# Context layer, top-2 expert layer, attention, then top-4 expert layer

A Trainium2 kernel in Tile, and a series of changes to it. Each change is traced through the code, then its result is given.

The residual stays in SBUF as `xres`, 16 tiles of 128 tokens by 256, while each layer adds its result to it. Both expert layers route tokens into a DRAM table, run it in slots of 128 rows with the expert's weights taken at a run-time offset, and scatter results to a second DRAM table that a combine loop adds back. Attention runs per batch over four head groups and two query blocks, with nine key tiles each (eight from the sequence, one from the context), and a run-time `tc.If` computes the row maxima when a bound is too large. Python generators held in `Chain` objects interleave projection, weight preparation and output work with the attention loop. Tile generates the semaphores, and the slots of pool tags order the reuse of buffers.

## The inputs

The reference program's inputs, by name, type and shape:

~~~text
x: float32 [2, 1024, 256]
ctx_2048: float32 [2, 77, 512]
mask_BxS2_if0: int32 [2, 77]
g_xattn: float32 [2]
g_ffn: float32 [2]
L0_xattn_W_in: float32 [256, 256]
L0_xattn_b_in: float32 [256]
L0_xattn_g_res: float32 [256]
L0_xattn_g_init: float32 [512]
L0_ffn_Wr: float32 [256, 8]
L0_ffn_br: float32 [8]
L0_ffn_W1: float32 [8, 256, 1024]
L0_ffn_b1: float32 [8, 1024]
L0_ffn_W2: float32 [8, 1024, 256]
L0_ffn_b2: float32 [8, 256]
L1_xattn_w_qkv: float32 [768, 256]
L1_xattn_w_proj: float32 [256, 256]
L1_xattn_b_proj: float32 [256]
L1_ffn_gate_w: float32 [32, 256]
L1_ffn_w1: float32 [32, 256, 192]
L1_ffn_w3: float32 [32, 256, 192]
L1_ffn_w2: float32 [32, 192, 256]
L1_ffn_e_bias: float32 [32]
~~~

## The kernel

This version passes the check below. Parts that the changes do not touch are left out, as marked.

~~~python
import math
from contextlib import ExitStack
import numpy as np
import concourse.bacc as bacc
import concourse.bass as bass
import concourse.tile as tile
from concourse import bass_utils, mybir
from concourse.bass import ds
F32 = mybir.dt.float32
F16 = mybir.dt.float16
BF16 = mybir.dt.bfloat16
I32 = mybir.dt.int32
AF = mybir.ActivationFunctionType
ALU = mybir.AluOpType
AX = mybir.AxisListType
PSUM = bass.MemoryType.PSUM
DRAM = bass.MemoryType.DRAM
P = 128
D = 256
S = 1024
T = 2048
NT = T // P
NC2 = 77
REG = 2048
def row_words(k):
    return D + 3 * k
E0, K0, H0 = 8, 2, 1024
E1, K1, I1 = 32, 4, 192
W1N = 8 * I1 + 3 * D
POOL_LO = tuple((e, n) for e in range(2) for n in range(2))
PREP = ((0, 1), (2, 3), (4, 5))
STEPS = (1, 4, 6, 8, 10)
NEXT = {1: 4, 2: 5, 3: 6}
WAHEAD = 18
LATE = {1: (6,), 3: (7,)}
STAGE = (4, 5, 6, 7, 5, 6, 7, None)
NS0 = (T * K0 + E0 * (P - 1)) // P
NS1 = (T * K1 + E1 * (P - 1)) // P
BIG = float(1 << 18)
EPS = 1e-5
NH, HD = 16, 16
NKT = S // P + 1
VW = 17
CLIM = 800.0
KR, KW = 99, 100
ORDER = (((0, 0), (0, 1), (1, 0), (1, 1), (2, 0), (2, 1), (3, 0), (3, 1)),
         ((0, 0), (0, 1), (1, 0), (1, 1), (2, 0), (3, 0), (3, 1), (2, 1)))
C_ID, C_US, C_ONE, C_LTI, C_LMT = 0, 128, 256, 384, 512
C_J = C_LMT + NC2
C_P = C_J + 96
C_E = C_P + 1
C_EC = C_E + 32
C_BLK = C_EC + 1
C_N = C_BLK + 8
Q_WIN, Q_GR, Q_BIN, Q_GI, Q_BR, Q_G4, Q_EB, Q_BP, Q_WR, Q_GW, Q_B1, Q_N = (
    0, 512, 514, 770, 1026, 1034, 1038, 1070, 1326, 1342, 1406, 1470)
def make_consts():
# ... lines 58 to 76 left out
    return c
def drain(g):
    for _ in g:
        pass
class Chain:
    def __init__(self, gens):
        self.gens = list(gens)
    def add(self, g):
        self.gens.append(g)
    def step(self):
        while self.gens:
            try:
                next(self.gens[0])
                return True
            except StopIteration:
                self.gens.pop(0)
        return False
    def rest(self):
        while self.step():
            pass
class Prog:
    def __init__(self, nc, tc, io, stop=None):
        self.nc, self.tc, self.io, self.stop = nc, tc, io, stop
    def rsqrt(self, pool, v, n):
        nc = self.nc
        y = pool.tile([P, n], F32, tag="nr_y", name="nr_y")
        t = pool.tile([P, n], I32, tag="nr_t", name="nr_t")
        a = pool.tile([P, n], F32, tag="nr_a", name="nr_a")
# ... lines 105 to 111 left out
    def stats(self, pool, xs, mul, add):
        nc = self.nc
        n = len(xs)
        mv = pool.tile([P, n, 2], F32, tag="ln_mv", name="ln_mv")
        v = pool.tile([P, n], F32, tag="ln_v", name="ln_v")
        for i, x in enumerate(xs):
            st = pool.tile([P, 6], F32, tag="ln_st", name="ln_st")
            nc.vector.bn_stats(st[:], x)
            nc.vector.bn_aggr(mv[:, i, :], st[:])
        nc.vector.tensor_scalar(v[:], mv[:, :, 1], mul, add, ALU.mult, ALU.add)
        return mv, self.rsqrt(pool, v[:], n)
    def scale_of(self, pool, tot, n):
        nc = self.nc
        t = pool.tile([P, n], I32, tag="sc_t", name="sc_t")
        u = pool.tile([P, 2, n], I32, tag="sc_u", name="sc_u")
        sv = pool.tile([P, 2, n], I32, tag="sc_s", name="sc_s")
        f = pool.tile([P, n], F32, tag="sc_f", name="sc_f")
# ... lines 129 to 136 left out
    def split3(self, pool, dst, src, shape, r=None):
        nc = self.nc
        if r is None:
            r = pool.tile(shape, F32, tag="s3r", name="s3r")[:]
        nc.vector.tensor_copy(dst[0], src)
        nc.vector.tensor_tensor(r, src, dst[0], ALU.subtract)
        nc.vector.tensor_copy(dst[1], r)
        nc.vector.tensor_tensor(dst[2], r, dst[1], ALU.subtract)
    def setup(self, cp):
        nc, io = self.nc, self.io
        self.x = cp.tile([P, NT, D], F32, name="xres")
        xv = io["x"].rearrange("b (i p) d -> p (b i) d", p=P)
        cst = cp.tile([P, C_N], F32, name="cst")
        par = cp.tile([P, Q_N], F32, name="par")
        self.cst, self.par = cst, par
        self.mi = cp.tile([NC2, 2], I32, name="mi")
# ... lines 153 to 161 left out
        idh = cp.tile([P, P], F16, name="idh")
        us16 = cp.tile([P, P], F16, name="us16")
        on16 = cp.tile([P, P], F16, name="on16")
# ... lines 165 to 168 left out
        self.idb = cp.tile([P, P], BF16, name="idb")
        nc.vector.tensor_copy(self.idb[:], self.ident)
        tg = cp.tile([P, 4], F32, name="tg")
        nc.scalar.activation(tg[:], par[:, Q_G4:Q_G4 + 4], AF.Tanh)
        self.tg = tg
    def depool_common(self, cp, wp, pp, big):
# ... lines 175 to 178 left out
        mf = wp.tile([NC2, 2], F32, name="mf")
        nc.vector.tensor_copy(mf[:], self.mi[:])
        pb = pp.tile([NC2, 512], F32, tag="pm", name="pb", bufs=1)
        nc.tensor.matmul(pb[:, 0:2], self.lti[:NC2, :NC2], mf[:], start=True, stop=True)
        bi = wp.tile([NC2, 2], F32, name="bi")
        ng = wp.tile([NC2, 2], F32, name="ng")
# ... lines 185 to 189 left out
        p1 = wp.tile([NC2, 1], F32, name="p1")
# ... lines 191 to 197 left out
        ss = wp.tile([P, 2], F32, name="ss")
# ... lines 199 to 205 left out
    def depool(self, b, C, cp, wp, pp):
# ... lines 207 to 211 left out
        for h in range(2):
            pc = pp.tile([NC2, 512], F32, tag="pth", name="pc", bufs=2)
# ... lines 214 to 217 left out
        oh = cp.tile([NC2, S], BF16, name=f"oh{b}")
# ... lines 219 to 223 left out
        pd = pp.tile([NC2, 512], F32, tag="pm", name="pd", bufs=1)
        nc.tensor.matmul(pd[:, :D], cst[:NC2, C_LMT:C_LMT + NC2], hp, start=True, stop=True)
        nc.vector.scalar_tensor_tensor(hp, pd[:, :D], tg0[:NC2], C["bt"], ALU.mult, ALU.add)
        dep = cp.tile([NC2, 3, D], BF16, name=f"dep{b}")
        self.split3(wp, [dep[:, q, :] for q in range(3)], hp, [NC2, D], C["r3"])
        self.dep.append(dep)
    def shift_scale(self, pool, mv, r, n, tag):
        nb = pool.tile([P, n], F32, tag=tag, name=tag, bufs=4)
        self.nc.vector.scalar_tensor_tensor(nb[:], mv[:, :, 0], -1.0, r, ALU.mult, ALU.mult)
        return nb
    def layer0_stats(self, tiles, wp):
        nc = self.nc
        mv, r = self.stats(wp, [self.x[:, i, :] for i in tiles], 1.0 + EPS, EPS * EPS)
        rt = wp.tile([P, len(tiles)], F32, tag="rt", name="rt", bufs=4)
        nc.vector.tensor_scalar(rt[:], r[:], self.tg[:, 0:1], None, ALU.mult)
        return self.shift_scale(wp, mv, rt[:], len(tiles), "nb0"), rt
    def layer0(self, i, nb, rt, j, wp, pp):
        nc = self.nc
        xn = wp.tile([P, D], F32, tag="xn", name="xn", bufs=2)
        nc.scalar.activation(xn[:], self.x[:, i, :], AF.Identity, bias=nb[:, j:j + 1], scale=rt[:, j:j + 1])
        pt = pp.tile([P, 2, P], F32, tag="pt", name="pt", bufs=2)
        for k in range(2):
            nc.tensor.transpose(pt[:, k, :], xn[:, P * k:P * k + P], self.ident)
        xt = wp.tile([P, 2, P], F32, tag="xt", name="xt", bufs=2)
        nc.scalar.copy(xt[:], pt[:])
        py = pp.tile([P, D], F32, tag="py", name="py")
# ... lines 250 to 255 left out
    def router(self, g, R, wp, pp):
        nc, tc = self.nc, self.tc
        E, K = R["E"], R["K"]
# ... lines 259 to 261 left out
        L = wp.tile([P, 4, E], F32, tag="L", name="L")
        nb = self.shift_scale(wp, mv, r[:], 4, "nb2") if R["act"] else None
        for j, i in enumerate(tiles):
            xn = wp.tile([P, D], F32, tag="xn2", name="xn2", bufs=R["nxn"])
# ... lines 266 to 269 left out
            pl = R["pay"].tile([P, row_words(K)], I32, tag=R["name"] + "pay", name="pay", bufs=R["npay"])
# ... lines 271 to 274 left out
            pt = pp.tile([P, 4, P], F16, tag=R["tags"][0], name="pth", bufs=R["tags"][2])
            for q in range(4):
                nc.tensor.transpose(pt[:, q, :], ph[:, P * q:P * q + P], self.idh[:])
            xt = wp.tile([P, 4, P], F16, tag="xth", name="xth", bufs=2)
            nc.scalar.copy(xt[:], pt[:])
            pg = pp.tile([P, 3, E], F32, tag=R["tags"][1], name="pg", bufs=R["tags"][3])
# ... lines 281 to 287 left out
        else:
            val = wp.tile([P, 4, E], F32, tag="val", name="val", bufs=R.get("one", 2))
# ... lines 290 to 292 left out
            sel = wp.tile([P, 4, E], F32, tag="sel", name="sel", bufs=R.get("one", 2))
            nc.vector.tensor_tensor(sel[:], val[:], R["bias"][:, None, :].to_broadcast([P, 4, E]), ALU.add)
        m8 = wp.tile([P, 4, 8], F32, tag="m8", name="m8")
        for j in range(4):
            nc.vector.max(m8[:, j, :], sel[:, j, :])
        if R["kind"] == "softmax":
            val = wp.tile([P, 4, E], F32, tag="val", name="val", bufs=R.get("one", 2))
# ... lines 300 to 302 left out
        rep = wp.tile([P, 4, E], F32, tag="rep", name="rep")
        for j in range(4):
            nc.vector.match_replace(rep[:, j, :], m8[:, j, :], sel[:, j, :], -3.0e38)
        mk = R["mk"].tile([P, 4, E], F16, tag="mk", name="mk")
        nc.vector.tensor_scalar(mk[:], rep[:], -2.9e38, None, ALU.is_lt)
        yield
        w = R["mk"].tile([P, 4, E], F32, tag="w", name="w", bufs=4 if R["kind"] == "softmax" else 2)
        sm = wp.tile([P, 4], F32, tag="sm", name="sm")
# ... lines 311 to 316 left out
        pr = pp.tile([P, 4, E], F32, tag=R["tags"][1], name="pr", bufs=R["tags"][3])
# ... lines 318 to 323 left out
        pv = wp.tile([P, 4, E], F32, tag="pv", name="pv")
        nc.vector.tensor_tensor(pv[:], R["noff"][:, None, :].to_broadcast([P, 4, E]), pr[:], ALU.subtract)
        nc.vector.tensor_tensor(pv[:], pv[:], mk[:], ALU.mult)
        cs = R["mk"].tile([P, E], F16, tag="cum", name="cum")
# ... lines 328 to 333 left out
        v8 = wp.tile([P, 4, 8], F32, tag="v8", name="v8")
        for j in range(4):
            nc.vector.max(v8[:, j, :], pv[:, j, :])
        ix = R["mk"].tile([P, 4, K], I32, tag="ix", name="ix")
        nc.vector.tensor_scalar(ix[:], v8[:, :, 0:K], -1.0, BIG, ALU.mult, ALU.add)
        eq = wp.tile([P, 4, K, E], F32, tag="eq", name="eq", bufs=R.get("one", 2))
# ... lines 340 to 342 left out
        wk = wp.tile([P, 4, 3, K], F32, tag="wk", name="wk")
# ... lines 344 to 360 left out
    def slot_rows(self, j, R, xg, wp, sc):
        nc = self.nc
        K = R["K"]
        rec = xg[:, D:].bitcast(F32).rearrange("p (a k) -> p a k", a=3)
        eq = wp.tile([P, K], F32, tag="sr_eq", name="sr_eq")
        t = wp.tile([P, 2, K], F32, tag="sr_t", name="sr_t")
        wd = wp.tile([P, 2], F32, tag="sr_wd", name="sr_wd", bufs=3)
        ix = wp.tile([P, 1], I32, tag="ixs", name="ixs", bufs=3)
# ... lines 369 to 374 left out
    def prefill(self, R, zt, e=None):
        E = R["E"]
        n = row_words(R["K"])
        v = R["xd"][0:(E + 1) * REG, :].rearrange("(e r) c -> r e c", r=REG)
        e0, e1 = (0, E + 1) if e is None else (e, e + 1)
        self.nc.sync.dma_start(v[0:P, e0:e1], zt[:, None, 0:n].to_broadcast([P, e1 - e0, n]))
    def tables(self, R, cp, wp, pp):
        nc, cst = self.nc, self.cst
        E, NS = R["E"], R["NS"]
        J = cst[:, C_J:C_J + NS]
        cf = wp.tile([P, E], F32, tag="t_cf", name="t_cf")
        nc.vector.tensor_copy(cf[:], R["cum"][:])
        pn = pp.tile([P, 4], F32, tag=R["tags"][1], name="pn", bufs=R["tags"][3])
        nc.tensor.matmul(pn[:E, 0:1], cf[:], self.ones[:, 0:1], start=True, stop=True)
        n = wp.tile([P, 1], F32, tag="t_n", name="t_n")
        ti = wp.tile([P, 1], I32, tag="t_ti", name="t_ti")
        tf = wp.tile([P, 1], F32, tag="t_tf", name="t_tf")
# ... lines 392 to 395 left out
        pe = pp.tile([P, 4], F32, tag=R["tags"][1], name="pe", bufs=R["tags"][3])
        nc.tensor.matmul(pe[:E, 0:1], self.lti[:E, :E], tf[:E], start=True, stop=True)
        te = wp.tile([P, 2], F32, tag="t_te", name="t_te")
        nc.vector.tensor_copy(te[:E, 0:1], pe[:E, 0:1])
        nc.vector.tensor_tensor(te[:E, 1:2], te[:E, 0:1], tf[:E], ALU.subtract)
        oh = wp.tile([P, NS], F32, tag="t_oh", name="t_oh")
        o2 = wp.tile([P, NS], F32, tag="t_o2", name="t_o2")
# ... lines 403 to 405 left out
        lh = wp.tile([P, 4, P], F32, tag="t_lh", name="t_lh")
# ... lines 407 to 411 left out
        ps = pp.tile([P, 4, NS], F32, tag=R["tags"][1], name="ps", bufs=R["tags"][3])
        for q in range(4):
            nc.tensor.matmul(ps[:, q, :], lh[:E, q, :], oh[:E], start=True, stop=True)
        v = wp.tile([P, 4, NS], F32, tag="t_v", name="t_v")
        nc.vector.tensor_copy(v[:], ps[:])
        A, B, N, U = (v[:, q, :] for q in range(4))
        t128 = wp.tile([P, NS], F32, tag="t_t128", name="t_t128")
        w0 = wp.tile([P, NS], F32, tag="t_w0", name="t_w0")
        a = wp.tile([P, NS], F32, tag="t_a", name="t_a")
# ... lines 421 to 427 left out
        row = cp.tile([P, NS], I32, name=R["name"] + "row")
        nc.vector.tensor_copy(row[:], a[:])
        rowp = cp.tile([P, NS], F32, name=R["name"] + "rowp")
        nc.vector.tensor_scalar(rowp[:], a[:], self.pcol, None, ALU.add)
        ex = cp.tile([P, NS], I32, name=R["name"] + "ex")
        nc.vector.tensor_scalar(a[:], A, R["wmul"] / REG, None, ALU.mult)
        nc.vector.tensor_copy(ex[:], a[:])
        lo = wp.tile([P, NS], F32, tag="t_lo", name="t_lo")
        hi = wp.tile([P, NS], F32, tag="t_hi", name="t_hi")
# ... lines 437 to 441 left out
        tr = cp.tile([P, NS], F32, name=R["name"] + "tr")
# ... lines 443 to 447 left out
        for n, t in enumerate(R.get("vals", ())):
            pt = pp.tile([E, P], F32, tag=R["tags"][1], name="pt_v", bufs=R["tags"][3])
            nc.tensor.transpose(pt[:], t[:], self.ident)
            tt = wp.tile([E, P], F32, tag="t_tt", name="t_tt", bufs=2)
            nc.vector.tensor_copy(tt[:], pt[:])
            pt = pp.tile([P, NS], F32, tag=R["tags"][1], name="pt_w", bufs=R["tags"][3])
            nc.tensor.matmul(pt[:], tt[:], oh[:E], start=True, stop=True)
            o = cp.tile([P, NS], F32, name=R["name"] + f"tab{n}")
            nc.vector.tensor_copy(o[:], pt[:])
            R["tab"].append(o)
    def w0_load(self, e, W, sp):
        nc, io = self.nc, self.io
        for n, w in enumerate((W["w1"], W["w"])):
            if STAGE[e]:
                t = w[:, STAGE[e], :].bitcast(F32)
            else:
                t = sp.tile([P, 2048], F32, tag="wst", name="wst")[:]
            if n == 0:
                nc.sync.dma_start(t.rearrange("p (k h) -> p k h", k=2), io["W1"][e].rearrange("(k p) h -> p k h", p=P))
            else:
                nc.sync.dma_start(t.rearrange("p (c d) -> p c d", c=8), io["W2"][e].rearrange("(c p) d -> p c d", p=P))
            W["wf"][e, n] = t
    def w0_prep(self, es, W, pp, tag="pw", bufs=1):
# ... lines 471 to 473 left out
        ss = W["small"].tile([P, 2, ne], F32, tag="w_ss", name="w_ss")
        for i, e in enumerate(es):
            pt = pp.tile([P, 2, P], F32, tag=tag, name="pt_w", bufs=bufs)
# ... lines 477 to 484 left out
        pt = pp.tile([P, m], F32, tag=tag, name="pt_w2", bufs=bufs)
# ... lines 486 to 513 left out
    def slot0_load(self, j, R, W, wp, pp):
# ... lines 515 to 517 left out
        xg = wp.tile([P, row_words(R["K"])], I32, tag="xg", name="xg", bufs=3)
# ... lines 519 to 523 left out
        for h, (r, copy) in enumerate(((rs, nc.vector.tensor_copy), (ra, nc.scalar.copy))):
            w = wp.tile([P, 4, 512], F16, tag="w1s", name="w1s", bufs=3)
            copy(w[:], wv[:, ds(r * 4096, 4096)].rearrange("p (a c) -> p a c", a=4)[:, :, 512 * h:512 * h + 512])
            w1.append(w)
        pt = pp.tile([P, 4, P], F16, tag="pt", name="pt", bufs=1)
        for q in range(4):
            nc.tensor.transpose(pt[:, q, :], xg[:, 64 * q:64 * q + 64].bitcast(F16), self.idh[:])
        xt = wp.tile([P, 4, P], F16, tag="xt", name="xt", bufs=3)
        nc.scalar.copy(xt[:], pt[:])
        return dict(xg=xg, w1=w1, xt=xt, r=rs)
    def slot0_up(self, j, c, R, W, wp, pp):
# ... lines 535 to 538 left out
        ph = pp.tile([P, 8, P], F32, tag="ph", name="ph", bufs=2)
        hh = wp.tile([P, 8, P], F16, tag="hh", name="hh", bufs=2)
        hl = wp.tile([P, 8, P], F16, tag="hl", name="hl", bufs=2)
        bflat = W["b1"][:, 0:ne, :].rearrange("p e c -> p (e c)")
        for h in range(2):
# ... lines 544 to 552 left out
            tb = wp.tile([P, 4, P], F32, tag="tb", name="tb", bufs=2)
# ... lines 554 to 559 left out
    def slot0_down(self, j, c, R, W, wp, pp):
# ... lines 561 to 565 left out
        py = pp.tile([P, 2, D], F32, tag="py", name="py", bufs=2)
# ... lines 567 to 571 left out
        y = wp.tile([P, D], F32, tag="y", name="y", bufs=2)
# ... lines 573 to 575 left out
    def y_out(self, R, ix, y):
        nc, tc = self.nc, self.tc
        b = nc.gpsimd.indirect_dma_start(out=R["y"][:], out_offset=bass.IndirectOffsetOnAxis(ap=ix[:, 0:1], axis=0),
                                         in_=y[:], in_offset=None)
        if R["ysc"]:
            tc.declare_no_dep(b.ins, group=R["name"] + "y", reason="every row of the results has one writer")
        tc.add_to_no_dep_group(R["name"] + "y", b.ins)
        R["ysc"].append(b)
    def attn_weights(self, cp, tp, last, sp, pp, dp, tag):
        nc, io, par = self.nc, self.io, self.par
        def stage(name):
            return sp.tile([P, 1024], F32, tag="wst", name=name)
# ... lines 588 to 592 left out
        wpj = tp.tile([P, 2, D], F32, name="wproj", bufs=1)
        nc.sync.dma_start(wpj[:], io["w_projT"].rearrange("(k p) n -> p k n", p=P))
        nc.vector.tensor_scalar(wpj[:], wpj[:], self.tg[:, 1:2], None, ALU.mult)
        bp = tp.tile([P, D], F32, name="bproj", bufs=1)
        nc.vector.tensor_scalar(bp[:], par[:, Q_BP:Q_BP + D], self.tg[:, 1:2], None, ALU.mult)
        wf = []
        ss = sp.tile([P, 2], F32, name="wqs", bufs=1)
        hs = sp.tile([P, 2, NH], F32, name="hs", bufs=1)
# ... lines 601 to 608 left out
        pt = pp.tile([P, 512], F32, tag=tag, name="pt_q")
# ... lines 610 to 614 left out
        w = cp.tile([P, 2, 2, 3 * D], F16, name="wqkv16")
# ... lines 616 to 618 left out
        kb = cp.tile([P, NH], F32, name="kb")
# ... lines 620 to 622 left out
        cn = sp.tile([P, NH, 2], F32, name="cn", bufs=1)
        nc.vector.tensor_reduce(cn[:].rearrange("p h b -> p b h"), cs.rearrange("p b (h d) -> p b h d", h=NH),
                                AX.X, ALU.add)
        cm = sp.tile([P, NH], F32, name="cm", bufs=1)
        nc.vector.tensor_reduce(cm[:], cn[:], AX.X, ALU.max)
        ct = pp.tile([NH, P], F32, tag=tag, name="ct")
        nc.tensor.transpose(ct[:], cm[:], self.ident)
        ch = sp.tile([NH, 1], F32, name="ch", bufs=1)
        nc.vector.tensor_reduce(ch[:], ct[:], AX.X, ALU.max)
        dg = sp.tile([NH, NH], F32, name="dg", bufs=1)
        nc.vector.tensor_scalar(dg[:], self.ident[:NH, :NH], ch[:], None, ALU.mult)
        cb = pp.tile([P, 512], F32, tag=tag, name="cb")
        nc.tensor.matmul(cb[:, 0:NH], self.ones[:NH], dg[:], start=True, stop=True)
        nc.vector.tensor_tensor(kb[:], kb[:], cb[:, 0:NH], ALU.max)
        return dict(w=w, inv=si, wpj=wpj, bp=bp, kb=kb, V=[], qkh={}, qT={}, kT={}, o={}, cneg=[], qn=[],
                    qkd=dp.tile([2, 4, P, 8, 2, 64], F32, name="qkd"))
    def attn_setup(self, A, cp):
        nc = self.nc
        cx = cp.tile([P, 2, 2 * D], F32, name="cx1")
        nc.sync.dma_start(cx[:NC2], self.io["ctx"].rearrange("b p d -> p b d"))
        A["cx"] = cx
        for b in range(2):
            V = cp.tile([P, NKT * NH * VW + 16], F32, name=f"vaug{b}")
# ... lines 646 to 651 left out
            A["cneg"].append(cp.tile([P, 8, NH], F32, name=f"cneg{b}"))
            A["qn"].append(cp.tile([P, 8, NH], F32, name=f"qn{b}"))
        qt = cp.tile([P, 8, 4, KW], BF16, name="qsp")
        kt = cp.tile([P, NKT, 4, KW], BF16, name="ksp")
        nc.gpsimd.memset(kt[:, NKT - 1], 0.0)
        nc.gpsimd.memset(kt[:, 0:NKT - 1, :, 96:KR], 1.0)
        nc.gpsimd.memset(kt[:NC2, NKT - 1, :, 96:KR], 1.0)
        A["qsp"], A["ksp"] = qt, kt
    def attn_qkv(self, b, j, mv, r, A, wp, pp):
        nc = self.nc
        xn = wp.tile([P, D], F32, tag="xna", name="xna")
        nc.vector.tensor_scalar(xn[:], self.x[:, 8 * b + j, :], mv[:, j, 0:1], r[:, j:j + 1], ALU.subtract, ALU.mult)
        nc.gpsimd.tensor_tensor(self.x[:, 8 * b + j, :], self.x[:, 8 * b + j, :], A["bp"][:], ALU.add)
        xh = wp.tile([P, 2 * D], F16, tag="xha", name="xha")
# ... lines 666 to 668 left out
        pt = pp.tile([P, 4, P], F16, tag="pa", name="pt_a")
        for q in range(4):
            nc.tensor.transpose(pt[:, q, :], xh[:, P * q:P * q + P], self.idh[:])
        xt = wp.tile([P, 4, P], F16, tag="xta", name="xta")
# ... lines 673 to 675 left out
        if b:
            pq = pp.tile([P, 512], F32, tag="pa", name="pq")
            pv = pp.tile([P, D], F32, tag="pm", name="pv1", bufs=1)
        else:
            t = pp.tile([P, 2, 512], F32, tag="ps", name="pqv")
            pq, pv = t[:, 0, :], t[:, 1, 0:D]
        n = 0
        for k in range(2):
# ... lines 684 to 687 left out
        n = 0
        for k in range(2):
            for s, q in ((0, 0), (0, 1), (1, 0)):
                nc.tensor.matmul(pv[:], xt[:, 2 * q + k, :], w[:, k, s, 512:768], start=(n == 0), stop=(n == 5))
                n += 1
        qe = wp.tile([P, 512], F32, tag="qe", name="qe")
        qk = qe[:]
        vo, vi = A["V"][b][1][:, j, :, 0:HD], pv[:].rearrange("p (h d) -> p h d", h=NH)
        if b:
            nc.vector.tensor_scalar(qk, pq[:], inv, None, ALU.mult)
# ... lines 698 to 701 left out
        sq = wp.tile([P, D], F32, tag="sqa", name="sqa", bufs=1)
# ... lines 703 to 708 left out
    def attn_bound(self, b, A, wp, pp):
        nc = self.nc
        a = wp.tile([P, 8, NH], F32, tag="ba", name="ba", bufs=1)
        t = wp.tile([P, 8, NH], I32, tag="bt", name="bt", bufs=1)
# ... lines 713 to 716 left out
        m = wp.tile([P, 1], F32, tag="bm", name="bm", bufs=1)
        nc.vector.tensor_reduce(m[:], a[:].rearrange("p a b -> p (a b)"), AX.X, ALU.max)
        pt = pp.tile([1, P], F32, tag="pa", name="pt_b")
        nc.tensor.transpose(pt[:], m[:], self.ident)
        f = wp.tile([1, 1], F32, tag="bf", name="bf", bufs=1)
        nc.vector.tensor_reduce(f[:], pt[:], AX.X, ALU.max)
        fl = wp.tile([1, 1], I32, tag="bfl", name="bfl", bufs=2)
        nc.vector.tensor_scalar(fl[:], f[:], CLIM, None, ALU.is_gt)
        return fl
    def attn_split(self, b, hg, side, A, wp, pp, act=False):
        nc = self.nc
        n = 8 + side
        if side == 0:
            sp, dst = A["qsp"], A["qT"][b, hg]
        else:
            sp, dst = A["ksp"], A["kT"][b, hg]
        r = wp.tile([P, 8, 4, HD], F32, tag="sr", name="sr", bufs=1)
        if (b, hg) not in A["qkh"]:
            t = wp.tile([P, 8, 2, 64], F32, tag="qkh", name="qkh")
            nc.sync.dma_start(t[:], A["qkd"][b, hg])
            A["qkh"][b, hg] = t
        src = A["qkh"][b, hg][:, :, side, :].rearrange("p t (h d) -> p t h d", h=4)
        parts = [(sp[:, 0:8], src, r[:])]
        if side:
            rc = wp.tile([P, 1, 4, HD], F32, tag="src", name="src", bufs=1)
            cs = A["cx"][:NC2, b:b + 1, 64 * hg:64 * hg + 64].rearrange("p t (h d) -> p t h d", h=4)
            parts.append((sp[:NC2, 8:9], cs, rc[:NC2]))
        for v, x, rr in parts:
            nc.vector.tensor_copy(v[:, :, :, 0:16], x)
            nc.vector.tensor_tensor(rr, x, v[:, :, :, 0:16], ALU.subtract)
            nc.vector.tensor_copy(v[:, :, :, 16:32], rr)
            if side == 0:
                nc.vector.tensor_tensor(v[:, :, :, 32:48], rr, v[:, :, :, 16:32], ALU.subtract)
                nc.vector.tensor_copy(v[:, :, :, 48:64], v[:, :, :, 0:16])
                nc.vector.tensor_copy(v[:, :, :, 64:80], v[:, :, :, 0:16])
                nc.vector.tensor_copy(v[:, :, :, 80:96], v[:, :, :, 16:32])
            else:
                nc.vector.tensor_tensor(v[:, :, :, 48:64], rr, v[:, :, :, 16:32], ALU.subtract)
                nc.vector.tensor_copy(v[:, :, :, 32:48], v[:, :, :, 0:16])
                nc.vector.tensor_copy(v[:, :, :, 80:96], v[:, :, :, 0:16])
                nc.vector.tensor_copy(v[:, :, :, 64:80], v[:, :, :, 16:32])
        yield
        if side == 0:
            c = A["cneg"][b][:, :, 4 * hg:4 * hg + 4]
            r1 = wp.tile([P, 8, 4], F32, tag="s3c", name="s3c")
            nc.vector.tensor_copy(sp[:, :, :, 96], c)
            nc.vector.tensor_tensor(r1[:], c, sp[:, :, :, 96], ALU.subtract)
            nc.vector.tensor_copy(sp[:, :, :, 97], r1[:])
            nc.vector.tensor_tensor(sp[:, :, :, 98], r1[:], sp[:, :, :, 97], ALU.subtract)
        for t0 in range(0, n, 2):
            m = min(2, n - t0)
            pt = pp.tile([KR, 2, 4, P], BF16, tag="pa", name="pt_h")
            for t in range(m):
                for h in range(4):
                    nc.tensor.transpose(pt[:, t, h, :], sp[:, t0 + t, h, 0:KR], self.idb[:])
            d = dst[:, :, P * t0:P * (t0 + m)].rearrange("p h (t c) -> p t h c", t=m)
            (nc.scalar.copy if act and (t0 // 2) % 2 else nc.vector.tensor_copy)(d, pt[:, 0:m])
            yield
    def attn_tiles(self, b, hg, side, A, ap):
        if side == 0:
            A["qT"][b, hg] = ap.tile([KR, 4, S], BF16, tag="qT", name="qT", bufs=2)
        else:
            A["kT"][b, hg] = ap.tile([KR, 4, NKT * P], BF16, tag="kT", name="kT", bufs=2)
    def attn_max(self, b, A, ap, wp, pp):
        nc = self.nc
        for side in range(2):
            self.attn_tiles(b, 0, side, A, ap)
        for hg in range(4):
            for side in range(2):
                d = A["kT" if side else "qT"]
                d[b, hg] = d[b, 0]
                for _ in self.attn_split(b, hg, side, A, wp, pp):
                    pass
            qT, kT = A["qT"][b, hg], A["kT"][b, hg]
            for t in range(8):
                mx = wp.tile([P, 4, 2], F32, tag="mx", name="mx")
                pc = pp.tile([P, 4, NC2], F32, tag="pm", name="pc_m", bufs=1)
                for h in range(4):
                    q = qT[0:96, h, P * t:P * t + P]
                    ps = pp.tile([P, 2, 512], F32, tag="ps", name="ps_m")
                    for c in range(2):
                        nc.tensor.matmul(ps[:, c, :], q, kT[0:96, h, 512 * c:512 * c + 512], start=True, stop=True)
                    nc.vector.tensor_reduce(mx[:, h, 0:1], ps[:].rearrange("p a b -> p (a b)"), AX.X, ALU.max)
                    nc.tensor.matmul(pc[:, h, :], q, kT[0:96, h, S:S + NC2], start=True, stop=True)
                nc.vector.tensor_reduce(mx[:, :, 1], pc[:], AX.X, ALU.max)
                m = wp.tile([P, 4], F32, tag="mneg", name="mneg")
                nc.vector.tensor_tensor(m[:], mx[:, :, 0], mx[:, :, 1], ALU.max)
                nc.vector.tensor_scalar(A["cneg"][b][:, t, 4 * hg:4 * hg + 4], m[:], -1.0, None, ALU.mult)
    def attn_heads(self, b, hg, qb, A, wp, pp):
# ... lines 806 to 808 left out
        acc = pp.tile([P, 512], F32, tag="acc", name="acc", bufs=1)
        prev = None
        for kt in range(NKT + 1):
            cur = []
            if kt < NKT:
                for pr in range(2):
                    ps = pp.tile([P, 2, 512], F32, tag="ps", name="ps")
# ... lines 816 to 819 left out
                    pe = wp.tile([P, 2, 512], F32, tag="pexp", name="pexp", bufs=4)
# ... lines 821 to 829 left out
        ot = wp.tile([P, 512], F32, tag="ot", name="ot")
        nc.vector.tensor_copy(ot[:], acc[:])
        pt = pp.tile([P, 4, 4, 32], F32, tag="pa", name="pt_o")
        for t in range(4):
            nc.tensor.transpose(pt[:, t].rearrange("p h d -> p (h d)"), ot[:, P * t:P * t + P], self.ident)
        rc = wp.tile([P, 4, 4], F32, tag="rc", name="rc")
# ... lines 836 to 839 left out
    def attn_out(self, b, qb, t, A, wp, pp):
        nc = self.nc
        x = self.x[:, 8 * b + 4 * qb + t, :]
        o = A["o"][b, qb]
        pt = pp.tile([P, 2, P], F32, tag="pa", name="pt_p")
        for k in range(2):
            nc.tensor.transpose(pt[:, k, :], o[:, t, P * k:P * k + P], self.ident)
        oT = wp.tile([P, 2, P], F32, tag="oT", name="oT", bufs=2)
        nc.vector.tensor_copy(oT[:], pt[:])
        py = pp.tile([P, D], F32, tag="pm", name="py_p", bufs=self.R1["tags"][3])
        for k in range(2):
            nc.tensor.matmul(py[:], oT[:, k, :], A["wpj"][:, k, :], start=(k == 0), stop=(k == 1))
        nc.vector.tensor_tensor(x, x, py[:], ALU.add)
        yield
    def attention(self, R0, dp, W1, route, after):
        nc, tc = self.nc, self.tc
        with ExitStack() as so:
            tp = so.enter_context(tc.tile_pool(name="att", bufs=2, side="right", reuse_waits="tile"))
            late = []
            def finish(b, qb, A, pp):
                for t in range(4):
                    yield from self.attn_out(b, qb, t, A, tp, pp)
                if route:
                    yield from route(2 * b + qb, tp, pp)
            with ExitStack() as st:
                pp = st.enter_context(tc.tile_pool(name="atp", bufs=2, space=PSUM, reuse_waits="tile"))
                self.attn_main(st, R0, dp, W1, tp, pp, finish, late)
            after()
            with tc.tile_pool(name="ltp", bufs=4, space=PSUM, reuse_waits="tile") as pp:
                self.R1["tags"] = ("pa", "pm", 4, 4)
                for a in late:
                    drain(finish(*a, pp))
    def attn_main(self, st, R0, dp, W1, tp, pp, finish, late):
        nc, tc = self.nc, self.tc
        ap = st.enter_context(tc.tile_pool(name="at", bufs=1, reuse_waits="tile"))
        with ExitStack() as s2:
            A = self.attn_weights(ap, tp, R0["ysc"][-1], s2.enter_context(tc.tile_pool(name="atst", bufs=5, reuse_waits="tile")), pp, dp, "pa")
        wp = st.enter_context(tc.tile_pool(name="atw", bufs=2, reuse_waits="tile"))
        v1 = st.enter_context(tc.tile_pool(name="v1", bufs=2, reuse_waits="tile"))
        with tc.issue_after(R0["ysc"][-1].ins):
            self.attn_setup(A, ap)
        drain(self.combine0(range(8), R0, wp, "pexp", 4))
        self.moe1_setup(tp)
        self.w1_scales(W1, ap, pp)
        def proj(b):
            mv, r = self.stats(wp, [self.x[:, 8 * b + j, :] for j in range(8)], 1.0, EPS)
            for j in range(8):
                yield from self.attn_qkv(b, j, mv, r, A, wp, pp)
        def split(b, hg, side, act=False):
            self.attn_tiles(b, hg, side, A, ap)
            yield from self.attn_split(b, hg, side, A, wp, pp, act)
        drain(proj(0))
        prep = Chain(self.w1_prep(e, W1, v1) for e in range(E1))
        bg = Chain([self.combine0(range(8, NT), R0, wp, "qkh", 2), proj(1)])
        def bound(b):
            fl = self.attn_bound(b, A, wp, pp)
            with tc.If(nc.values_load(fl[0:1, 0:1], min_val=0, max_val=1) > 0):
                qkh = A["qkh"]
                A["qkh"] = {}
                self.attn_max(b, A, ap, wp, pp)
                A["qkh"] = qkh
        bound(0)
        drain(split(0, 0, 1, True))
        drain(split(0, 0, 0, True))
        A["left"] = {(b, qb): 4 for b in range(2) for qb in range(2)}
        for b in range(2):
            for qb in range(2):
                A["o"][b, qb] = (tp if b else wp).tile([P, 4, D], F32, tag="otok", name="otok", bufs=2)
            for hg, qb in ORDER[b]:
                nxt = {(0, 0): (b, 1), (1, 0): (b, 2), (2, 0): (b, 3), (3, 0): (1, 0) if b == 0 else None}.get((hg, qb))
                if nxt == (1, 0):
                    bg.rest()
                    bound(1)
                if nxt:
                    first = Chain([split(*nxt, 1), split(*nxt, 0)])
                for _ in self.attn_heads(b, hg, qb, A, wp, pp):
                    first.step()
                    if (b, hg, qb) == (1, 2, 0):
                        first.step()
                    bg.step()
                    prep.step()
                if qb == 1 or (b, hg, qb) == (1, 2, 0):
                    first.rest()
                A["left"][b, qb] -= 1
                if A["left"][b, qb] == 0:
                    if (b, qb) == (1, 1):
                        late.append((b, qb, A))
                    else:
                        bg.add(finish(b, qb, A, pp))
        bg.rest()
        prep.rest()
    def w1_norm(self, e, W, sp):
        nc, io = self.nc, self.io
        t = sp.tile([P, 2048], F32, tag="wst", name="wsq")
        for n, src in enumerate(("w1", "w3", "w2")):
            nc.sync.dma_start(t[:, 384 * n:384 * n + 384], io[src][e].rearrange("a b -> (a b)").rearrange("(p c) -> p c", p=P))
        nc.scalar.activation(t[:, 0:768], t[:, 0:768], AF.Square, accum_out=W["ss"][:, 0, e:e + 1])
        nc.scalar.activation(t[:, 768:1152], t[:, 768:1152], AF.Square, accum_out=W["ss"][:, 1, e:e + 1])
    def w1_scales(self, W, cp, pp):
        nc = self.nc
        pt = pp.tile([P, 2 * E1], F32, tag="pa", name="pt_v")
# ... lines 941 to 948 left out
    def w1_prep(self, e, W, sp):
        nc, io = self.nc, self.io
        wf = sp.tile([P, 2, 2, I1], F32, tag="v_wf", name="v_wf")
        for n, src in enumerate(("w1", "w3")):
            nc.sync.dma_start(wf[:, :, n, :], io[src][e].rearrange("(k p) i -> p k i", p=P))
        w2 = sp.tile([P, 2, D], F32, tag="v_w2", name="v_w2")
# ... lines 955 to 958 left out
        wo = sp.tile([P, W1N], F16, tag="v_wo", name="v_wo", bufs=1)
# ... lines 960 to 971 left out
    def moe1_setup(self, cp):
        nc, R = self.nc, self.R1
        w3 = cp.tile([P, 2, 3, E1], BF16, name="gw3", bufs=1)
        self.split3(cp, [w3[:, :, q, :] for q in range(3)],
                    self.par[:, Q_GW:Q_GW + 2 * E1].rearrange("p (k e) -> p k e", k=2), [P, 2, E1])
        R["w3"] = w3
        R["noff"] = cp.tile([P, E1], F32, name="noff1", bufs=1)
        nc.vector.tensor_scalar(R["noff"][:], self.cst[:, C_E:C_E + E1], -1.0, BIG, ALU.mult, ALU.add)
        R["pay"] = cp
    def slot1_load(self, j, R, W, wp, pp):
        nc = self.nc
        rr = nc.sync.value_load(R["row"][0:1, j:j + 1], min_val=0, max_val=E1 * REG)
        xg = wp.tile([P, row_words(K1)], I32, tag="xg", name="xg", bufs=6)
        nc.sync.dma_start(xg[:], R["xd"][ds(rr, P), :])
        return dict(xg=xg)
    def slot1_xT(self, j, c, wp, pp):
        nc = self.nc
        xg = c["xg"]
        pt = pp.tile([P, 4, P], F16, tag="pt", name="pt", bufs=2)
        for q in range(4):
            self.pe_last = nc.tensor.transpose(pt[:, q, :], xg[:, 64 * q:64 * q + 64].bitcast(F16), self.idh[:])
        xt = wp.tile([P, 4, P], F16, tag="xt", name="xt", bufs=3)
        nc.scalar.copy(xt[:], pt[:])
        c["xt"] = xt
    def slot1_up(self, j, c, R, W, wp, pp):
# ... lines 997 to 1004 left out
        pu = pp.tile([P, 2, I1], F32, tag="pu", name="pu", bufs=2)
# ... lines 1006 to 1011 left out
        sg = wp.tile([P, I1], F32, tag="sg", name="sg")
        nc.scalar.activation(sg[:], pu[:, 0, :], AF.Silu, scale=inv1)
        af = wp.tile([P, I1], F32, tag="af", name="af")
        nc.vector.scalar_tensor_tensor(af[:], pu[:, 1, :], f, sg[:], ALU.mult, ALU.mult)
        a = wp.tile([P, 2, D], F16, tag="a16", name="a16", bufs=4)
# ... lines 1017 to 1021 left out
    def slot1_aT(self, j, c, wp, pp):
        nc = self.nc
        a = c["a"]
        pt = pp.tile([P, 2, 2, P], F16, tag="pa", name="pt_a", bufs=2)
        for s in range(2):
            for h in range(2):
                nc.tensor.transpose(pt[:, s, h, :], a[:, s, P * h:P * h + P], self.idh[:])
        at = wp.tile([P, 2, 2, P], F16, tag="aT", name="aT")
        nc.vector.tensor_copy(at[:], pt[:])
        c["at"] = at
    def slot1_down(self, j, c, R, W, wp, pp):
        nc = self.nc
        ne = min(j + 1, E1)
        at, r = c["at"], c["r"] + 8 * I1
        wv = W["w"][:, 0:ne, :].rearrange("p e c -> p (e c)")
        py = pp.tile([P, D], F32, tag="py", name="py", bufs=2)
        for n, (s, h, m) in enumerate(((0, 0, 0), (1, 0, 0), (0, 0, 1), (0, 1, 2), (1, 1, 2))):
            nc.tensor.matmul(py[:], at[:, s, h, :], wv[:, ds(r + m * D, D)], start=(n == 0), stop=(n == 4))
        y = wp.tile([P, D], F32, tag="y", name="y", bufs=4)
        nc.scalar.activation(y[:], py[:], AF.Copy, scale=c["sc"])
        self.y_out(R, c["ix"], y)
    def moe1_weights(self, W):
        nc = self.nc
        mp = W["st"].enter_context(self.tc.tile_pool(name="m1", bufs=1, reuse_waits="tile"))
        W["w"] = mp.tile([P, E1, W1N], F16, name="w1r")
        for e in range(WAHEAD):
            self.w1_back(e, W)
    def w1_back(self, e, W):
        self.nc.sync.dma_start(W["w"][:, e, :], W["wd"][P * e:P * e + P, :])
    def moe1(self, R, W):
        nc, tc = self.nc, self.tc
        with ExitStack() as st:
            mp = st.enter_context(tc.tile_pool(name="m1t", bufs=1, side="right", reuse_waits="tile"))
            pp = st.enter_context(tc.tile_pool(name="m1p", bufs=2, space=PSUM, reuse_waits="tile"))
            R["tags"] = ("pt", "py", 2, 2)
            R["vals"] = W["vals"][1:]
            with ExitStack() as s2:
                self.tables(R, mp, s2.enter_context(tc.tile_pool(name="tab1", bufs=1, side="right", reuse_waits="tile")), pp)
            wp = st.enter_context(tc.tile_pool(name="m1w", bufs=2, side="right", reuse_waits="tile"))
            st.enter_context(tc.manual_schedule(engines={mybir.EngineType.SP}))
            ctx = {}
            for t in range(NS1 + 5):
                if t + WAHEAD < E1:
                    self.w1_back(t + WAHEAD, W)
                if t < NS1:
                    ctx[t] = self.slot1_load(t, R, W, wp, pp)
                if 0 <= t - 1 < NS1:
                    self.slot1_xT(t - 1, ctx[t - 1], wp, pp)
                if 0 <= t - 2 < NS1:
                    self.slot1_up(t - 2, ctx[t - 2], R, W, wp, pp)
                if 0 <= t - 4 < NS1:
                    self.slot1_aT(t - 4, ctx[t - 4], wp, pp)
                if 0 <= t - 5 < NS1:
                    self.slot1_down(t - 5, ctx.pop(t - 5), R, W, wp, pp)
        W["st"].close()
        with ExitStack() as st:
            wp = st.enter_context(tc.tile_pool(name="c1w", bufs=NT, reuse_waits="tile"))
            yv = R["y"][0:T * K1, :].rearrange("(i p k) d -> p i k d", p=P, k=K1)
            ov = self.io["out"].rearrange("b (i p) d -> p (b i) d", p=P)
            for i in range(NT):
                yt = wp.tile([P, K1, D], F32, tag="yt", name="yt")
                nc.sync.dma_start(yt[:], yv[:, i])
                nc.vector.tensor_tensor(yt[:, 0:2, :], yt[:, 0:2, :], yt[:, 2:4, :], ALU.add)
                nc.gpsimd.tensor_tensor(yt[:, 0, :], yt[:, 0, :], yt[:, 1, :], ALU.add)
                nc.vector.tensor_tensor(yt[:, 0, :], self.x[:, i, :], yt[:, 0, :], ALU.add)
                nc.scalar.dma_start(ov[:, i, :], yt[:, 0, :])
    def run(self):
        nc, tc, io = self.nc, self.tc, self.io
        with ExitStack() as top:
            cp = top.enter_context(tc.tile_pool(name="cp", bufs=1, reuse_waits="tile"))
            dp = top.enter_context(tc.tile_pool(name="dp", bufs=1, space=DRAM))
            self.setup(cp)
            zt = cp.tile([P, row_words(K1)], I32, name="zt")
# ... lines 1095 to 1097 left out
            R1["xd"] = dp.tile([(E1 + 1) * REG, row_words(K1)], I32, name="xd1")
            R1["y"] = dp.tile([T * K1 + NS1 * P, D], F32, name="y1")
            self.R1 = R1
            W1 = dict(wd=dp.tile([P * E1, W1N], F16, name="w1wd"))
            W1["ss"] = cp.tile([P, 2, E1], F32, name="w1ss")
            self.W1 = W1
            W1["vals"] = [None] + [cp.tile([P, E1], F32, name=f"v1_{n}") for n in range(3)]
            R0 = self.moe0(cp, dp, zt)
            if self.stop == "x2":
                with tc.tile_pool(name="c0w", bufs=1, reuse_waits="tile") as wp:
# ... lines 1108 to 1110 left out
            R1["mk"] = top.enter_context(tc.tile_pool(name="mk1", bufs=2, reuse_waits="tile"))
# ... lines 1112 to 1117 left out
    def dump(self):
        ov = self.io["out"].rearrange("b (i p) d -> p (b i) d", p=P)
        for g in range(4):
            self.nc.sync.dma_start(ov[:, 4 * g:4 * g + 4, :], self.x[:, 4 * g:4 * g + 4, :])
    def moe0(self, cp, dp, zt):
        nc, tc, io, cst = self.nc, self.tc, self.io, self.cst
        with ExitStack() as st:
            mp = st.enter_context(tc.tile_pool(name="m0", bufs=1, reuse_waits="tile"))
            sm = st.enter_context(tc.tile_pool(name="m0s", bufs=2, reuse_waits="tile"))
            R = dict(name="r0", E=E0, K=K0, NS=NS0, kind="softmax", gate=self.tg[:, 2:3], wmul=1, tags=("pth", "pm", 2, 1), sc=[], ysc=[], w=[], npay=16, nxn=4, act=True, lo=nc.vector, wdw=row_words(K0))
            R["xd"] = dp.tile([(E0 + 1) * REG, row_words(K0)], I32, name="xd0")
            R["y"] = dp.tile([T * K0 + NS0 * P, D], F32, name="y0")
            R["mk"] = st.enter_context(tc.tile_pool(name="mk0", bufs=2, reuse_waits="tile"))
            W = dict(small=sm)
            W["w"] = mp.tile([P, E0, 4096], F16, name="wall0")
            W["w1"] = mp.tile([P, E0, 4096], F16, name="w1all0")
            W["inv"] = mp.tile([P, E0], F32, name="inv0")
            W["b1"] = mp.tile([P, E0, 8], F32, name="b1tab")
            W["b1T"] = self.par[:, Q_B1:Q_B1 + 8 * E0].rearrange("p (e c) -> p e c", c=8)
            W["b1sq"] = mp.tile([P, E0], F32, name="b1sq")
            W["wf"] = {}
            st.enter_context(tc.manual_schedule(engines={mybir.EngineType.SP}))
            with ExitStack() as s2:
                W["pp"] = s2.enter_context(tc.tile_pool(name="m0p", bufs=1, space=PSUM, reuse_waits="tile"))
                w1p = s2.enter_context(tc.tile_pool(name="l0c", bufs=1, reuse_waits="tile"))
                pp = s2.enter_context(tc.tile_pool(name="l0p", bufs=2, space=PSUM, reuse_waits="tile"))
                R["pay"] = s2.enter_context(tc.tile_pool(name="pay0", bufs=16, reuse_waits="tile"))
                wp = s2.enter_context(tc.tile_pool(name="l0w", bufs=3, reuse_waits="tile"))
                tbp = s2.enter_context(tc.tile_pool(name="tab0", bufs=1, reuse_waits="tile"))
                tw = s2.enter_context(tc.tile_pool(name="l0t", bufs=1, reuse_waits="tile"))
                C = self.depool_common(w1p, tw, pp, [W[n][:, E0 - 1, :] for n in ("w1", "w")])
# ... lines 1149 to 1151 left out
                b2 = mp.tile([E0, D], F32, name="b2r")
# ... lines 1153 to 1156 left out
                bq = tw.tile([P, E0, 8], F32, name="bq")
# ... lines 1158 to 1162 left out
                w3 = mp.tile([P, 2, 3, E0], BF16, name="wr3")
# ... lines 1164 to 1167 left out
                R["noff"] = mp.tile([P, E0], F32, name="noff0")
# ... lines 1169 to 1178 left out
            with ExitStack() as s2:
                wp = s2.enter_context(tc.tile_pool(name="s0w", bufs=2, reuse_waits="tile"))
                pp = s2.enter_context(tc.tile_pool(name="s0p", bufs=2, space=PSUM, reuse_waits="tile"))
                sp = s2.enter_context(tc.tile_pool(name="m0w", bufs=2, reuse_waits="tile"))
                self.w0_load(7, W, sp)
                ctx = {}
                for t in range(NS0 + 2):
# ... lines 1186 to 1198 left out
                    if 8 <= j < 8 + NT:
                        i = j - 8
                        pw = pp.tile([P, 512], F32, tag="py", name="pw")
                        nc.tensor.transpose(pw[:E0, :P], R["w"][i // 4][:, i % 4, :], self.ident)
                        wt = wp.tile([E0, P], F32, tag="wt", name="wt", bufs=1)
                        nc.scalar.copy(wt[:], pw[:E0, :P])
                        pb2 = pp.tile([P, 512], F32, tag="py", name="pb2")
# ... lines 1206 to 1208 left out
    def combine0(self, tiles, R, wp, tag, bufs):
        nc = self.nc
        yv = R["y"][0:T * K0, :].rearrange("(i p k) d -> p i k d", p=P, k=K0)
        for i in tiles:
            yt = wp.tile([P, K0, D], F32, tag=tag, name="yt", bufs=bufs)
            nc.sync.dma_start(yt[:], yv[:, i])
            nc.gpsimd.tensor_tensor(yt[:, 0, :], yt[:, 0, :], yt[:, 1, :], ALU.add)
            nc.vector.tensor_tensor(self.x[:, i, :], self.x[:, i, :], yt[:, 0, :], ALU.add)
            yield
NAMES = dict(x="x", ctx="ctx_2048", W1="L0_ffn_W1", W2="L0_ffn_W2", b2="L0_ffn_b2",
# ... lines 1219 to 1225 left out
    def halves(w):
        return w.reshape(2, P, -1).transpose(1, 0, 2).reshape(P, -1)
    def rows(v):
        return np.broadcast_to(v[None, :], (P, v.shape[0]))
# ... lines 1230 to 1236 left out
def build(arrays, stop=None):
    nc = bacc.Bacc("TRN2", target_bir_lowering=False, num_devices=1)
    io = {k: nc.dram_tensor(k, v.shape, mybir.dt.from_np(v.dtype), kind="ExternalInput").ap()
          for k, v in arrays.items()}
    io["out"] = nc.dram_tensor("out", (2, S, D), F32, kind="ExternalOutput").ap()
    with tile.TileContext(nc, schedule_with_timeline_sim=True) as tc:
        Prog(nc, tc, io, stop).run()
    nc.compile()
    return nc
def kernel(**inputs):
    arrays = host_arrays(inputs)
    res = bass_utils.run_bass_kernel_spmd(build(arrays), [arrays], core_ids=[0])
    return res.results[0]["out"]
~~~

## The check

Each version is built for the chip and then run in the instruction-level simulator with its race detector on. The run must end, and the outputs must be finite and agree with the reference within bounds. A version can fail by a data race (a PSUM bank conflict among them), a semaphore race, a deadlock, NaN or inf, wrong values, a read of memory that it has not written, or a refusal by the build. The simulator fills memory that was never written with NaN and refuses most reads of bytes that still belong to an earlier tile. Tile gives a tile its slot at its first write; tiles of one tag take their slots in the order in which the code first writes them, while other ready work may be reordered; a deadlock over slots is found when the kernel is built.

## Change 1, to the kernel above

This one passes the check and is taken as given; some later changes start from it.

~~~diff
--- before.py
+++ after.py
@@ -31,7 +31,6 @@
 PREP = ((0, 1), (2, 3), (4, 5))
 STEPS = (1, 4, 6, 8, 10)
 NEXT = {1: 4, 2: 5, 3: 6}
-WAHEAD = 18
 LATE = {1: (6,), 3: (7,)}
 STAGE = (4, 5, 6, 7, 5, 6, 7, None)
 NS0 = (T * K0 + E0 * (P - 1)) // P
@@ -661,7 +660,6 @@
         nc = self.nc
         xn = wp.tile([P, D], F32, tag="xna", name="xna")
         nc.vector.tensor_scalar(xn[:], self.x[:, 8 * b + j, :], mv[:, j, 0:1], r[:, j:j + 1], ALU.subtract, ALU.mult)
-        nc.gpsimd.tensor_tensor(self.x[:, 8 * b + j, :], self.x[:, 8 * b + j, :], A["bp"][:], ALU.add)
         xh = wp.tile([P, 2 * D], F16, tag="xha", name="xha")
         nc.vector.tensor_copy(xh[:, 0:D], xn[:])
         nc.vector.tensor_tensor(xh[:, D:2 * D], xn[:], xh[:, 0:D], ALU.subtract)
@@ -844,31 +842,29 @@
         pt = pp.tile([P, 2, P], F32, tag="pa", name="pt_p")
         for k in range(2):
             nc.tensor.transpose(pt[:, k, :], o[:, t, P * k:P * k + P], self.ident)
-        oT = wp.tile([P, 2, P], F32, tag="oT", name="oT", bufs=2)
+        oT = wp.tile([P, 2, P], F32, tag="oT", name="oT", bufs=1)
         nc.vector.tensor_copy(oT[:], pt[:])
-        py = pp.tile([P, D], F32, tag="pm", name="py_p", bufs=self.R1["tags"][3])
+        py = pp.tile([P, D], F32, tag="pm", name="py_p", bufs=1)
         for k in range(2):
             nc.tensor.matmul(py[:], oT[:, k, :], A["wpj"][:, k, :], start=(k == 0), stop=(k == 1))
+        nc.vector.tensor_tensor(x, x, A["bp"][:], ALU.add)
         nc.vector.tensor_tensor(x, x, py[:], ALU.add)
         yield
     def attention(self, R0, dp, W1, route, after):
         nc, tc = self.nc, self.tc
         with ExitStack() as so:
             tp = so.enter_context(tc.tile_pool(name="att", bufs=2, side="right", reuse_waits="tile"))
+            pp = so.enter_context(tc.tile_pool(name="atp", bufs=2, space=PSUM, reuse_waits="tile"))
             late = []
-            def finish(b, qb, A, pp):
+            def finish(b, qb, A):
                 for t in range(4):
                     yield from self.attn_out(b, qb, t, A, tp, pp)
                 if route:
                     yield from route(2 * b + qb, tp, pp)
             with ExitStack() as st:
-                pp = st.enter_context(tc.tile_pool(name="atp", bufs=2, space=PSUM, reuse_waits="tile"))
                 self.attn_main(st, R0, dp, W1, tp, pp, finish, late)
             after()
-            with tc.tile_pool(name="ltp", bufs=4, space=PSUM, reuse_waits="tile") as pp:
-                self.R1["tags"] = ("pa", "pm", 4, 4)
-                for a in late:
-                    drain(finish(*a, pp))
+            Chain(late).rest()
     def attn_main(self, st, R0, dp, W1, tp, pp, finish, late):
         nc, tc = self.nc, self.tc
         ap = st.enter_context(tc.tile_pool(name="at", bufs=1, reuse_waits="tile"))
@@ -922,10 +918,7 @@
                     first.rest()
                 A["left"][b, qb] -= 1
                 if A["left"][b, qb] == 0:
-                    if (b, qb) == (1, 1):
-                        late.append((b, qb, A))
-                    else:
-                        bg.add(finish(b, qb, A, pp))
+                    (late if (b, qb) == (1, 1) else bg.gens).append(finish(b, qb, A))
         bg.rest()
         prep.rest()
     def w1_norm(self, e, W, sp):
@@ -1042,16 +1035,14 @@
         self.y_out(R, c["ix"], y)
     def moe1_weights(self, W):
         nc = self.nc
-        mp = W["st"].enter_context(self.tc.tile_pool(name="m1", bufs=1, reuse_waits="tile"))
-        W["w"] = mp.tile([P, E1, W1N], F16, name="w1r")
-        for e in range(WAHEAD):
-            self.w1_back(e, W)
-    def w1_back(self, e, W):
-        self.nc.sync.dma_start(W["w"][:, e, :], W["wd"][P * e:P * e + P, :])
+        W["mp"] = W["st"].enter_context(self.tc.tile_pool(name="m1", bufs=1, reuse_waits="tile"))
+        W["w"] = W["mp"].tile([P, E1, W1N], F16, name="w1r")
+        for e in range(E1):
+            nc.sync.dma_start(W["w"][:, e, :], W["wd"][P * e:P * e + P, :])
     def moe1(self, R, W):
         nc, tc = self.nc, self.tc
         with ExitStack() as st:
-            mp = st.enter_context(tc.tile_pool(name="m1t", bufs=1, side="right", reuse_waits="tile"))
+            mp = W["mp"]
             pp = st.enter_context(tc.tile_pool(name="m1p", bufs=2, space=PSUM, reuse_waits="tile"))
             R["tags"] = ("pt", "py", 2, 2)
             R["vals"] = W["vals"][1:]
@@ -1061,8 +1052,6 @@
             st.enter_context(tc.manual_schedule(engines={mybir.EngineType.SP}))
             ctx = {}
             for t in range(NS1 + 5):
-                if t + WAHEAD < E1:
-                    self.w1_back(t + WAHEAD, W)
                 if t < NS1:
                     ctx[t] = self.slot1_load(t, R, W, wp, pp)
                 if 0 <= t - 1 < NS1:
@@ -1075,7 +1064,7 @@
                     self.slot1_down(t - 5, ctx.pop(t - 5), R, W, wp, pp)
         W["st"].close()
         with ExitStack() as st:
-            wp = st.enter_context(tc.tile_pool(name="c1w", bufs=NT, reuse_waits="tile"))
+            wp = st.enter_context(tc.tile_pool(name="c1w", bufs=4, reuse_waits="tile"))
             yv = R["y"][0:T * K1, :].rearrange("(i p k) d -> p i k d", p=P, k=K1)
             ov = self.io["out"].rearrange("b (i p) d -> p (b i) d", p=P)
             for i in range(NT):
~~~

## Change 2, on top of change 1

~~~diff
--- before.py
+++ after.py
@@ -660,6 +660,7 @@
         nc = self.nc
         xn = wp.tile([P, D], F32, tag="xna", name="xna")
         nc.vector.tensor_scalar(xn[:], self.x[:, 8 * b + j, :], mv[:, j, 0:1], r[:, j:j + 1], ALU.subtract, ALU.mult)
+        nc.gpsimd.tensor_tensor(self.x[:, 8 * b + j, :], self.x[:, 8 * b + j, :], A["bp"][:], ALU.add)
         xh = wp.tile([P, 2 * D], F16, tag="xha", name="xha")
         nc.vector.tensor_copy(xh[:, 0:D], xn[:])
         nc.vector.tensor_tensor(xh[:, D:2 * D], xn[:], xh[:, 0:D], ALU.subtract)
~~~

The change adds to `attn_qkv` a GpSimd instruction that adds `A["bp"]` to the current tile of `self.x`, after `xn` is computed. Two things are to be checked: whether the new write to `self.x` is ordered after the reads by `stats` and by `xn`, and whether each tile of `self.x` receives `A["bp"]` exactly once across `attn_qkv` and `attn_out`.

`proj(b)` calls `self.stats` on the eight tiles of its batch before its first `attn_qkv`, and `xn` reads `self.x[:, 8 * b + j, :]` on VectorE one line above the new write. The two engines run separate streams, but both accesses name the same bytes of one tile, so Tile makes the GpSimd write wait for the earlier reads. `mv`, `r` and `xn` are all taken without the bias. The order holds.

`proj(0)` and `proj(1)` each run `attn_qkv` for eight values of `j`, so the new line adds `A["bp"]` to 16 tiles. `attn_out` still has `nc.vector.tensor_tensor(x, x, A["bp"][:], ALU.add)`, and four `finish` generators with four values of `t` reach the same 16 tiles. Tile 0, for example, becomes x + bp in `attn_qkv`, and then x + 2 bp + `py` in `attn_out`. `A["bp"]` is the projection bias times the tanh gate, which the layer adds once. The last loop of `moe1` adds `self.x[:, i, :]` to the output, so all 2048 rows carry a surplus bias and the values are wrong.

Verdict: it gives wrong values.

Result: the version gave wrong values.

~~~text
output 0 (2, 1024, 256): relative error 2.487e-01 (under 2e-2 is asked for); farthest at (0, 719, 225): -8.999133110046387 for 5.101166725158691
~~~

## Change 3, on top of change 1

~~~diff
--- before.py
+++ after.py
@@ -1042,7 +1042,7 @@
     def moe1(self, R, W):
         nc, tc = self.nc, self.tc
         with ExitStack() as st:
-            mp = W["mp"]
+            mp = st.enter_context(tc.tile_pool(name="m1t", bufs=1, side="right", reuse_waits="tile"))
             pp = st.enter_context(tc.tile_pool(name="m1p", bufs=2, space=PSUM, reuse_waits="tile"))
             R["tags"] = ("pt", "py", 2, 2)
             R["vals"] = W["vals"][1:]
~~~

The change gives the results of `tables` a pool of their own, `m1t`, on the right side, in place of pool `m1` that also holds `w1r`. Two things are to be checked: whether `m1t` opens and closes in stack order with `tab1` and `m1w` and fits beside `w1r`, and whether its tiles stay live until the last slot has read them.

`m1t` is entered on `st` and opens on the right side. `tab1` opens above it there and closes with `s2`, and only then does `m1w` open on the right. `ExitStack` unwinds in reverse, so `m1w` closes before `m1t`; `m1` sits on the other side and closes later through `W["st"].close()`. For size, `NS1` = (8192 + 4064) // 128 = 95, so `row`, `rowp`, `ex`, `tr` and three `tab` tiles take 380 bytes each, 2,660 per partition. `w1r` takes 32 × 2304 × 2 = 147,456. The version it starts from held those 2,660 bytes in `m1` during the same loop, so the sum beside `tab1` or `m1w` does not grow. The stack order and the fit hold.

Each of the seven tiles has its own name as tag with `bufs=1`, and one writer pass in `tables`, so none rotates out. `slot1_load` reads `R["row"]` up to t = 94, `slot1_up` handles slot 94 at t = 96, and `slot1_down` at t = 99. `range(NS1 + 5)` ends at 99, and `st` exits after it. The tiles stay live for every slot.

Verdict: it passes the check.

Result: the version passed the check.

## Change 4, to the kernel above

~~~diff
--- before.py
+++ after.py
@@ -685,6 +685,7 @@
                 nc.tensor.matmul(pq[:], xt[:, 2 * q + k, :], w[:, k, s, 0:512], start=(n == 0), stop=(n == 5))
                 n += 1
         yield
+        pv = pp.tile([P, D], F32, tag="pm", name="pv1", bufs=1)
         n = 0
         for k in range(2):
             for s, q in ((0, 0), (0, 1), (1, 0)):
@@ -747,14 +748,14 @@
             nc.vector.tensor_copy(v[:, :, :, 16:32], rr)
             if side == 0:
                 nc.vector.tensor_tensor(v[:, :, :, 32:48], rr, v[:, :, :, 16:32], ALU.subtract)
-                nc.vector.tensor_copy(v[:, :, :, 48:64], v[:, :, :, 0:16])
-                nc.vector.tensor_copy(v[:, :, :, 64:80], v[:, :, :, 0:16])
-                nc.vector.tensor_copy(v[:, :, :, 80:96], v[:, :, :, 16:32])
+                nc.gpsimd.tensor_copy(v[:, :, :, 48:64], v[:, :, :, 0:16])
+                nc.gpsimd.tensor_copy(v[:, :, :, 64:80], v[:, :, :, 0:16])
+                nc.gpsimd.tensor_copy(v[:, :, :, 80:96], v[:, :, :, 16:32])
             else:
                 nc.vector.tensor_tensor(v[:, :, :, 48:64], rr, v[:, :, :, 16:32], ALU.subtract)
-                nc.vector.tensor_copy(v[:, :, :, 32:48], v[:, :, :, 0:16])
-                nc.vector.tensor_copy(v[:, :, :, 80:96], v[:, :, :, 0:16])
-                nc.vector.tensor_copy(v[:, :, :, 64:80], v[:, :, :, 16:32])
+                nc.gpsimd.tensor_copy(v[:, :, :, 32:48], v[:, :, :, 0:16])
+                nc.gpsimd.tensor_copy(v[:, :, :, 80:96], v[:, :, :, 0:16])
+                nc.gpsimd.tensor_copy(v[:, :, :, 64:80], v[:, :, :, 16:32])
         yield
         if side == 0:
             c = A["cneg"][b][:, :, 4 * hg:4 * hg + 4]
@@ -779,12 +780,9 @@
             A["kT"][b, hg] = ap.tile([KR, 4, NKT * P], BF16, tag="kT", name="kT", bufs=2)
     def attn_max(self, b, A, ap, wp, pp):
         nc = self.nc
-        for side in range(2):
-            self.attn_tiles(b, 0, side, A, ap)
         for hg in range(4):
             for side in range(2):
-                d = A["kT" if side else "qT"]
-                d[b, hg] = d[b, 0]
+                self.attn_tiles(b, hg, side, A, ap)
                 for _ in self.attn_split(b, hg, side, A, wp, pp):
                     pass
             qT, kT = A["qT"][b, hg], A["kT"][b, hg]
~~~

The change takes `pv` from tag `pm` for both batches, moves six copies in `attn_split` to GpSimd, and has `attn_max` allocate `qT` and `kT` per head group. Two things are to be checked: whether every `pv` gets the single `pm` slot without a circular wait, and whether two buffers each suffice for `qT` and `kT` in `attn_max` while earlier tiles still have later readers.

For batch 1, `if b:` makes one `pv1` and the added line rebinds `pv` before a matmul writes it. A tile takes its slot at its first write, so the abandoned one takes none. Each `pv` is filled by six matmuls and drained through `vi`, and `proj` runs its `attn_qkv` calls one after another, so the single `pm` slot passes along without a circle. The six GpSimd copies stay inside SBUF tile `sp`, where Tile orders them.

`attn_max` now makes four `qT` tiles over `bufs=2`, so the body of the `tc.If` uses both slots. A conditional block is scheduled as one unit and needs both free to start. `bound(1)` is called at `(3, 0)` of batch 0, when `first.rest()` has already filled `qT` of head group 3: one slot held, one free.

That tile's readers, `attn_heads` for (0, 3, 0) and (0, 3, 1), follow the block. They need tag `ps`, whose `ps_m` tiles inside the block come first in code order. The block waits for the `qT` slot, the slot for the heads, the heads for the block: a deadlock.

Verdict: it deadlocks.

Result: the version deadlocked.

~~~text
DeadlockException: Deadlock detected!
Tile wk_15309 (needed by I-15310, InstIota from kernel.py::344) is waiting for a slot of tag 'wk' (without tag= or offset=, a tile's tag is its name) of pool 'att' (bufs=2); all of that tag's slots are held by wk_13450, wk_14082.
Tile qT_11405 (needed by I-11404, BassTileConditionalBlock from kernel.py::894) is waiting for a slot of tag 'qT' (without tag= or offset=, a tile's tag is its name) of pool 'at' (bufs=2); only 1 of that tag's slots is held (by qT_11080), but this control-flow block can't start until as many are free as its body uses.
If the tiles on a line above must be live at the same time, raise bufs= for their tag or give some of them another tag.
  line 1246, in kernel: res = bass_utils.run_bass_kernel_spmd(build(arrays), [arrays], core_ids=[0])
[cut]
~~~
